# A change to a kernel

A Trainium2 kernel in raw Bass. Each change is traced through the code before it is run; then its result is given, and at the end why.

## The inputs

From the reference program:

~~~python
kernel_name = 'mk_prb_d1_jaxref_r4_76b4dd'
~~~

The reference program's inputs, by name, type and shape:

~~~text
L0_attn_x: float32 [4, 1024, 256]
L0_attn_Wb: float32 [256, 256]
L0_attn_init_A: float32 [256, 16]
L0_attn_init_B: float32 [16, 256]
L0_attn_ln_gamma: float32 [256]
L0_attn_ln_beta: float32 [256]
L0_attn_Wp: float32 [256, 256]
L0_ffn_router_w: float32 [32, 256]
L0_ffn_router_b: float32 [32]
L0_ffn_weights1: float32 [32, 256, 64]
L0_ffn_bias1: float32 [32, 64]
L0_ffn_weights2: float32 [32, 64, 256]
L0_ffn_bias2: float32 [32, 256]
~~~

## The kernel

This version passes the check below. Parts that the changes do not touch are left out, as marked.

~~~python
from contextlib import ExitStack
import concourse.bass as bass
from concourse import mybir
from concourse.alu_op_type import AluOpType as ALU
F32 = mybir.dt.float32
BF16 = mybir.dt.bfloat16
I32 = mybir.dt.int32
ACT = mybir.ActivationFunctionType
AX = mybir.AxisListType
P = 128
D = 256
KH = D // P
N = 4096
TILES = N // P
BATCHES = 4
TB = TILES // BATCHES
TG = TB // 2
GT = TG * P
R = 16
CHUNK = 64
CB = TB * P // CHUNK
CG = CB // 2
E = 32
# ... lines 24 to 26 left out
CLEARED = 12
# ... lines 28 to 31 left out
QUEUE = 8
LR = 0.01 * 2.0
SCALING = 2.0
EPS = 1e-5
PK = 1 << 12
EARLY = [("ident", P), ("w64", KH * 64), ("rb", E), ("edesc", E), ("wp", KH * D), ("a", KH * R), ("gb", KH * 2)]
LATE = [("eiota", E), ("icol", 1), ("ones", P), ("ntri", P), ("sh", 6 * P), ("blk", P), ("diag", GT),
# ... lines 39 to 41 left out
        self.at, self.k = at, 0
# ... lines 43 to 45 left out
def build(nc, x, early, late, wx, out):
    ctx = ExitStack()
    with ctx:
        def sb(name, shape, dt=F32):
            return ctx.enter_context(nc.sbuf_tensor(name, shape, dt))
        def sem(name):
            return ctx.enter_context(nc.semaphore(name))
# ... lines 53 to 57 left out
        l_sb = sb("l_sb", [P, sum(w for _, w in LATE)])
        col = {}
        for t, names in ((e_sb, EARLY), (l_sb, LATE)):
            at = 0
            for n, w in names:
                col[n] = t[:, at:at + w]
                at += w
# ... lines 65 to 72 left out
        shift = [col["sh"][:, i * P:(i + 1) * P] for i in range(6)]
        wpgt = sb("wpgt", [P, KH, D])
        gbn = sb("gbn", [P, KH, 2])
        ws = sb("ws", [2, D])
        bwa = sb("bwa", [P, KH, R])
        g1b1 = sb("g1b1", [P, 2, R])
        at2 = sb("at2", [P, D])
        ones_bf = sb("ones_bf", [P, P], BF16)
        ntri_bf = sb("ntri_bf", [P, P], BF16)
        reset2 = sb("reset2", [P, KH * 2 * R, CB])
        x_all = sb("x_all", [P, TILES, D])
        xn_all = sb("xn_all", [P, TILES, D])
        xt_all = sb("xt_all", [P, TILES // TG, KH, GT])
        aeff = sb("aeff", [P, 2, 2, D])
# ... lines 87 to 90 left out
        def before_xst(shape):
            size = 1
            for w in shape[1:]:
                size *= w
            view = shared[0:shape[0], used[0]:used[0] + size]
            used[0] += size
            assert used[0] <= KH * (N + P)
            names = "abcd"[:len(shape) - 1]
            return view.rearrange(f"p ({' '.join(names)}) -> p {' '.join(names)}", **dict(zip(names, shape[1:])))
        e_raw = before_xst([P, TILES, R])
        e_all = sb("e_all", [P, BATCHES, TB + 1, R])
        p_all = sb("p_all", [P, BATCHES, TB + 1, R])
        nr = sb("nr", [P, 2, TILES])
        sums = sb("sums", [P, 2, TILES])
        ms = sb("ms", [P, TILES, 2])
        r2 = sb("r2", [P, 2, TILES])
        zero = sb("zero", [P, 512], BF16)
        stats = sb("stats", [P, TB, 6])
        mv = sb("mv", [P, TB, 2])
        nrm = sb("nrm", [P, 4, TB])
        lg = before_xst([P, 3, TB, E])
        oh_all = sb("oh_all", [P, E, TILES], BF16)
        best = sb("best", [P, 2, TB])
        cin = before_xst([P, E, TILES])
        place = before_xst([P, E, TILES])
        squares = shared[:, used[0] - 2 * E * TILES:used[0]].rearrange("p (t d) -> p t d", d=D)
        reset = before_xst([P, E, TILES])
        rt = before_xst([P, 10, E])
        qi = sb("qi", [P, E], I32)
        vi = sb("vi", [P, 4, TILES], I32)
# ... lines 121 to 127 stand in the diff
        sraw = sb("sraw", [2, R, CB])
        sacc = sb("sacc", [2, R, CB])
        accm = before_xst([P, KH, 2, P])
        sqb = before_xst([P, 2, KH, P])
        saccm = sb("saccm", [2, 2, P])
        sqa = before_xst([P, 2, D])
        cols = sb("cols", [P, 6, 2])
        dnb = before_xst([P, 2, P])
        midm = before_xst([P, 2, GT])
        WX = KH * H + 1 + D
# ... lines 138 to 140 left out
        SLOTS = 4
        xs_s = xn_all[:, 0:SLOTS * TG, :].rearrange("p (s t) d -> p s t d", s=SLOTS)
        ps = ctx.enter_context(nc.psum_tensor("ps", [P, 8, 512], F32))
        x_in = [sem(f"x_in{g}") for g in range(TILES // TG)]
        early_in, late_in = sem("early_in"), sem("late_in")
        dv = sem("dv")
        pad_ok, wa_ps, w64_ok, made_ok, g1_ps, g1_ok = (sem(n) for n in ("pad_ok", "wa_ps", "w64_ok", "made_ok", "g1_ps", "g1_ok"))
        var_ok, dev_ok, nr_ok, lg_ps, lg_read, ep_ok, oh_ok = (sem(n) for n in ("var_ok", "dev_ok", "nr_ok", "lg_ps", "lg_read", "ep_ok", "oh_ok"))
        xn_ok, tr_ps, xt_ok = pair("xn_ok"), pair("tr_ps"), pair("xt_ok")
# ... lines 150 to 152 left out
        sq_ok, v2_ok, sd2_ok, eb_ok = sem("sq_ok"), sem("v2_ok"), sem("sd2_ok"), sem("eb_ok")
        sh_ps, q_ok, e_ok, acc_ps, macc_ok, acc_ok, accm_ok = (sem(n) for n in ("sh_ps", "q_ok", "e_ok", "acc_ps", "macc_ok", "acc_ok", "accm_ok"))
        at_ps, sqa_ok, sqb_ok, cb_ps, cb_ok, nsq_ps, nsq_ok = (sem(n) for n in ("at_ps", "sqa_ok", "sqb_ok", "cb_ps", "cb_ok", "nsq_ps", "nsq_ok"))
        tn_ok, nb_ps, beff_ok, aeff_ok, mid_ps, mid_ok = (sem(n) for n in ("tn_ok", "nb_ps", "beff_ok", "aeff_ok", "mid_ps", "mid_ok"))
        o_ps, o_read = pair("o_ps"), pair("o_read")
# ... lines 158 to 160 left out
        added = [sem(f"added{s}") for s in range(QUEUE)]
        stored = sem("stored")
        tr = [ps[:, 2 * s:2 * s + 2, :] for s in range(SLOTS)]
        lgp = [ps[:, 4 + i, :].rearrange("p (t c) -> p t c", t=TB) for i in range(2)]
        wa = ps[:, 6, 0:KH * R].rearrange("p (k r) -> p k r", k=KH)
        g1p = ps[:, 7, 0:2 * R].rearrange("p (k r) -> p k r", k=2)
        wsp = ps[0:2, 7, 256:512]
        rank = ps[:, 4:6, :].rearrange("p b n -> p (b n)")
        total = ps[:, 6:8, :].rearrange("p b n -> p (b n)")
        rowp = ps[0:1, 4, 0:256]
        shp = [ps[:, h, 0:TG * 96].rearrange("p (t g c) -> p t g c", t=TG, g=3) for h in range(2)]
        sp_ = ps[0:2, 0, :]
# ... lines 173 to 179 stand in the diff
        op = [ps[:, 4 + t // 2, (t % 2) * D:(t % 2 + 1) * D] for t in range(TB)]
        hp = [ps[0:H, s % BANKS, 0:P] for s in range(RING)]
        yp = [ps[:, BANKS + s % BANKS, 0:D] for s in range(RING)]
        x_v = x.rearrange("(t p) d -> p t d", p=P)
        out_v = out.rearrange("(t p) d -> p t d", p=P)
        xs_v = xs_dram.rearrange("(t p) d -> p t d", p=P)
        y_v = y_dram.rearrange("(i p) d -> p i d", p=P)
        ROUNDS = ITEMS // RING
# ... lines 188 to 193 stand in the diff
            for free in (*xst_ps, *y_ps, *y_ok):
# ... lines 195 to 200 stand in the diff
                    skip_runtime_bounds_check_because="the routing's minimum with E - 1 bounds them")
                return values
            def load_weights(i, s, expert):
                sync.wait_ge(y_ps[s], CREDIT + i)
# ... lines 205 to 213 left out
            sync.wait_ge(scattered, 16 * TILES)
            sync.wait_ge(acc_ps, 2)
            with sync.Fori(0, 2) as b:
                for s in range(SLOTS):
                    sync.wait_ge(xst_ps[s], CREDIT + b)
                    sync.dma_start(xs_s[:, s], xs_v[:, bass.ds((b * SLOTS + s) * TG, TG), :]).then_inc(xs_in[s], 16)
            with sync.Fori(1, ROUNDS) as i:
                experts = experts_of(i)
                for q in range(2):
                    for s in range(q * HALF, (q + 1) * HALF):
                        load_weights(i, s, experts[s])
# ... lines 225 to 233 stand in the diff
        def _(pool):
            clear = [(h_s[H:H + 1], 1.0),
                     (zero[:], 0.0), (p_all[:, :, 0], 0.0), (e_all[:, :, TB], 0.0), (qe[:, :, 0, R:], 0.0),
                     (macc[:, :, :, 0:1], 0.0), (sraw[:, :, 0:1], 0.0), (reset2[:], 1.0),
                     (reset2[:, :, 0:1], 0.0), (reset[:], 1.0), (reset[:, :, 0:1], 0.0), (ones_bf[:], 1.0)]
            for i, (what, value) in enumerate(clear):
                nc.gpsimd.memset(what, value).then_inc(pad_ok, 1)
                pool.wait_ge(pad_ok, i + 1)
            pool.wait_ge(early_in, 16)
            pool.wait_ge(late_in, 16)
            made = [nc.gpsimd.tensor_scalar(wpgt[:, k], wpt[:, k], gb[:, k, 0:1], None, ALU.mult) for k in range(KH)]
            made += [nc.gpsimd.tensor_scalar(gbn[:, :, 0], gb[:, :, 0], -1.0, None, ALU.mult),
                     nc.gpsimd.tensor_copy(gbn[:, :, 1], gb[:, :, 1]),
                     nc.gpsimd.tensor_scalar(at2[:], col["atrep"], SCALING, None, ALU.mult),
# ... lines 248 to 251 left out
            for t in range(TILES):
                pool.indirect_dma_start(xs_dram, bass.IndirectOffsetOnAxis(vi[:, 1, t:t + 1], axis=0),
                                        xn_all[:, t, :], None).then_inc(scattered, 16)
            pool.wait_ge(beff_ok, 6)
            for h in range(2):
                pool.wait_ge(o_ps[h], 2)
# ... lines 258 to 275 stand in the diff
            def keep_logits(b):
# ... lines 277 to 283 stand in the diff
                for h in range(2):
                    for t in range(b * TB + h * TG, b * TB + (h + 1) * TG):
                        last = nc.scalar.activation(xn_all[:, t], x_all[:, t], ACT.Identity, bias=nr[:, 1, t:t + 1],
                                                    scale=nr[:, 0, t:t + 1], accum_out=sums[:, 0, t:t + 1])
# ... lines 288 to 302 stand in the diff
                for t in range(TB):
# ... lines 304 to 311 stand in the diff
                    nc.scalar.activation(qe[:, h * TG:(h + 1) * TG, 1:3, R:], shp[h][:, :, 1:3, R:], ACT.Copy).then_inc(e_ok, 1)
                act.wait_ge(acc_ps, b + 1)
                if b:
                    act.wait_ge(acc_ok, b)
                for k in range(KH):
                    nc.scalar.activation(macc[:, k, :, 1:], accp[:, k, 0:(CB - 1) * 2 * R].rearrange("p (c r) -> p r c", r=2 * R), ACT.Copy)
                nc.scalar.activation(sraw[:, :, 1:], sp_[:, 0:(CB - 1) * 2 * R].rearrange("p (c r) -> p r c", r=2 * R)[:, 0:R, :],
                                     ACT.Copy).then_inc(macc_ok, 1)
                act.wait_ge(acc_ok, b + 1)
                for k in range(KH):
                    nc.scalar.activation(accm[:, k].rearrange("p h (r c) -> p h r c", c=CG),
                                         acc[:, k, 0:R, :].rearrange("p r (h c) -> p h r c", c=CG), ACT.Copy)
                nc.scalar.activation(saccm[:].rearrange("p h (r c) -> p h r c", c=CG),
                                     sacc[:].rearrange("p r (h c) -> p h r c", c=CG), ACT.Copy).then_inc(accm_ok, 1)
                for h in range(2):
                    act.wait_ge(at_ps, 2 * b + h + 1)
                    if b:
                        act.wait_ge(cb_ok, b)
                    nc.scalar.activation(sqa[:, h], atp[h], ACT.Square, accum_out=cols[:, 0, h:h + 1]).then_inc(sqa_ok, 1)
                act.wait_ge(nsq_ok, b + 1)
                nc.scalar.activation(cols[:, 3], cols[:, 2], ACT.Sqrt, scale=LR * LR).then_inc(tn_ok, 1)
            for b in range(3):
                updates(b)
            with act.Fori(0, 2) as b:
                for s in range(SLOTS):
                    act.wait_ge(xst_ps[s], CREDIT + b + 1)
                    nc.scalar.activation(xst[:, 1, bass.ds((b * SLOTS + s) * GT, GT)], tr[s][:, 1], ACT.Copy).then_inc(xst_ok[s], 1)
# ... lines 339 to 344 left out
        def _(dve):
# ... lines 346 to 349 left out
            def mine(instruction):
                instruction.then_inc(dv, 1)
                dve.wait_ge(dv, n())
            def norm(b):
                for t in range(TB):
                    if t % TG == 0:
                        dve.wait_ge(x_in[2 * b + t // TG], 16)
                    last = vec.bn_stats(stats[:, t], x_all[:, b * TB + t])
                mine(last)
                for t in range(TB):
                    last = vec.bn_aggr(mv[:, t], stats[:, t])
                mine(last)
                vec.tensor_scalar(nrm[:, 0], mv[:, :, 1], EPS, None, ALU.add).then_inc(var_ok, 1)
                dve.wait_ge(dev_ok, b + 1)
                mine(vec.reciprocal(nrm[:, 2], nrm[:, 1]))
                mine(vec.tensor_tensor(nrm[:, 3], nrm[:, 2], nrm[:, 2], ALU.mult))
                mine(vec.tensor_tensor(nrm[:, 3], nrm[:, 3], nrm[:, 0], ALU.mult))
                mine(vec.tensor_scalar(nrm[:, 3], nrm[:, 3], -0.5, 1.5, ALU.mult, ALU.add))
                now = slice(b * TB, (b + 1) * TB)
                mine(vec.tensor_tensor(nr[:, 0, now], nrm[:, 2], nrm[:, 3], ALU.mult))
                vec.scalar_tensor_tensor(nr[:, 1, now], mv[:, :, 0], -1.0, nr[:, 0, now], ALU.mult, ALU.mult).then_inc(nr_ok, 1)
            def choose(b):
                dve.wait_ge(lg_ps, b + 1)
                wide = lambda row: row.unsqueeze(1).broadcast_to([P, TB, E])
                deep = lambda number: number.unsqueeze(2).broadcast_to([P, TB, E])
                vec.tensor_tensor(lg[:, 0], lgp[b % 2][:, :, 0:E], wide(col["rb"]), ALU.add).then_inc(lg_read, 1)
                dve.wait_ge(lg_read, b + 1)
                mine(vec.tensor_reduce(best[:, 0], lg[:, 0], AX.X, ALU.max))
                mine(vec.tensor_tensor(lg[:, 1], lg[:, 0], deep(best[:, 0]), ALU.is_ge))
                mine(vec.tensor_tensor(lg[:, 2], lg[:, 1], wide(edesc), ALU.mult))
# ... lines 380 to 385 stand in the diff
            for k in range(KH):
                vec.tensor_scalar(w64[:, k, E:E + R], wa[:, k], gb[:, k, 0:1], None, ALU.mult)
                last = vec.tensor_scalar(bwa[:, k], wa[:, k], gb[:, k, 1:2], None, ALU.mult)
            last.then_inc(w64_ok, 1)
            for b in range(BATCHES):
                if b + 1 < BATCHES:
                    norm(b + 1)
# ... lines 393 to 418 stand in the diff
                    dve.wait_ge(sh_ps, 2 * b + h + 1)
                    for g in range(3):
                        t = b * TB + h * TG
                        last = vec.tensor_tensor(qe[:, h * TG:(h + 1) * TG, g, 0:R], shp[h][:, :, g, 0:R],
                                                 r2[:, 0, t:t + TG].unsqueeze(2).broadcast_to([P, TG, R]), ALU.mult)
                    last.then_inc(q_ok, 1)
            def sum_chunks(b):
                dve.wait_ge(macc_ok, b + 1)
                vec.tensor_tensor_scan(acc.rearrange("p k r c -> p (k r c)"), carry,
                                       macc[:].rearrange("p k r c -> p (k r c)"), 0.0, ALU.mult, ALU.add)
                vec.tensor_tensor_scan(sacc[:].rearrange("p r c -> p (r c)"), carry[0:2, 0:R * CB],
                                       sraw[:].rearrange("p r c -> p (r c)"), 0.0, ALU.mult, ALU.add).then_inc(acc_ok, 1)
                dve.wait_ge(acc_ok, b + 1)
                for h in range(2):
                    for k in range(KH):
                        v = acc[:, k, R:, h * CG:(h + 1) * CG]
                        last = vec.tensor_tensor(sqb[:, h, k].rearrange("p (r c) -> p r c", c=CG), v, v, ALU.mult)
                last.then_inc(sqb_ok, 1)
            def add_base(pairs):
                for q in pairs:
                    dve.wait_ge(base_ps, q + 1)
                    xo = x_all[:, 2 * q:2 * q + 2, :]
                    vec.tensor_tensor(xo, pairp[q % 4], xo, ALU.add).then_inc(base_added, 1)
            def mask(b, h):
# ... lines 443 to 448 stand in the diff
                    xo = x_all[:, b * TB + t:b * TB + t + 2, :]
                    last = vec.tensor_tensor(xo, ps[:, 4 + t // 2, :].rearrange("p (t d) -> p t d", t=2), xo, ALU.add)
                last.then_inc(o_read[h], 1)
            def norms(b):
                dve.wait_ge(cb_ps, b + 1)
                dve.wait_ge(sqa_ok, 2 * b + 2)
                vec.tensor_tensor(cols[:, 1], cbp, cols[:, 0], ALU.add).then_inc(cb_ok, 1)
# ... lines 456 to 458 left out
                mine(vec.tensor_scalar(cols[:, 4], cols[:, 3], 1e-6, None, ALU.add))
                mine(vec.reciprocal(cols[:, 5], cols[:, 4]))
                mine(vec.tensor_scalar(cols[:, 4], cols[:, 5], 1.0, -LR, ALU.min, ALU.mult))
                mine(vec.tensor_scalar(cols[:, 5], cols[:, 4], SCALING, None, ALU.mult))
                for h in range(2):
                    vec.tensor_scalar(dnb[:, h], ident, cols[:, 4, h:h + 1], None, ALU.mult)
                for h in range(2):
                    last = vec.scalar_tensor_tensor(aeff[:, b % 2, h], atp[h], cols[:, 5, h:h + 1], at2[:], ALU.mult, ALU.add)
                last.then_inc(aeff_ok, 1)
            def clipped_b(b):
                for h in range(2):
                    dve.wait_ge(nb_ps, 2 * b + h + 1)
                    for k in range(KH):
                        vec.tensor_tensor(beff[:, h, k].rearrange("p (r c) -> p r c", c=CG), acc[:, k, R:, h * CG:(h + 1) * CG],
                                          nbp[h].rearrange("p (r c) -> p r c", c=CG), ALU.mult).then_inc(dv, 1)
                    dve.wait_ge(dv, n(2))
                    vec.tensor_tensor(beff[:, h], beff[:, h], btrep, ALU.add).then_inc(beff_ok, 1)
            def step(b):
                apart(b)
# ... lines 478 to 483 left out
                    mask(b - 1, 0)
                    mask(b - 1, 1)
                norms(b)
# ... lines 487 to 499 stand in the diff
            mine(vec.tensor_copy(tiles, qi[:]))
            always = col["ones"][:, 0:E]
            vec.tensor_tensor_scan(cn, always, num, 0.0, ALU.mult, ALU.add).then_inc(dv, 1)
            vec.tensor_tensor_scan(ct, always, tiles, 0.0, ALU.mult, ALU.add).then_inc(dv, 1)
            dve.wait_ge(dv, n(2))
            mine(vec.tensor_tensor(off, cn, num, ALU.subtract))
            mine(vec.tensor_tensor(dist, ct, tiles, ALU.subtract))
            mine(vec.tensor_tensor(dist, dist, off, ALU.subtract))
# ... lines 508 to 515 stand in the diff
            dve.wait_ge(place_ok, 1)
            vec.tensor_tensor(vi[:, 3], vi[:, 1], vi[:, 2], ALU.add)
            mine(vec.tensor_scalar(cmp, ct, icol, None, ALU.is_le))
            mine(vec.tensor_reduce(item[:, 2:3], cmp, AX.X, ALU.add))
            mine(vec.tensor_scalar(item[:, 0:1], item[:, 2:3], float(E - 1), None, ALU.min))
            mine(vec.scalar_tensor_tensor(sel, eiota, item[:, 0:1], dist, ALU.is_equal, ALU.mult))
            mine(vec.tensor_reduce(item[:, 3:4], sel, AX.X, ALU.add))
# ... lines 523 to 528 stand in the diff
            clipped_b(0)
            add_base(range(6, 8))
            dve.wait_ge(item_ps, 1)
            vec.tensor_copy(item_row[:], rowp).then_inc(row_ok, 1)
            step(1)
            step(2)
            with dve.Fori(0, 2) as b:
                for s in range(SLOTS):
                    dve.wait_ge(xst_ps[s], CREDIT + b + 1)
                    vec.tensor_copy(xst[:, 0, bass.ds((b * SLOTS + s) * GT, GT)], tr[s][:, 0]).then_inc(xst_ok[s], 1)
            with dve.Fori(0, ROUNDS) as i:
                for s in range(RING):
                    dve.wait_ge(y_ps[s], CREDIT + i + 1)
                    if s % HALF == 0:
                        dve.wait_ge(y_out[s // HALF], CREDIT + 16 * i)
# ... lines 544 to 552 stand in the diff
                pe.sem_inc(free, CREDIT)
            mm = nc.tensor.matmul
            pe.wait_ge(early_in, 16)
            for m in range(KH):
                for k in range(KH):
                    last = mm(wa[:, m], wp[:, k, m * P:(m + 1) * P], a_w[:, k], start=(k == 0), stop=(k == KH - 1))
            last.then_inc(wa_ps, 1)
            def transpose_group(s, rows, done):
                for t in range(TG):
# ... lines 562 to 567 stand in the diff
                    if b:
                        pe.wait_ge(xt_ok[h], 2 * b)
                    transpose_group(h, xn_all[:, b * TB + h * TG:b * TB + (h + 1) * TG], tr_ps[h])
                pe.wait_ge(w64_ok, 1)
                if b > 1:
                    pe.wait_ge(ep_ok, b - 1)
                for h in range(2):
                    pe.wait_ge(xt_ok[h], 2 * b + 2)
                    for t in range(TG):
                        for k in range(KH):
                            last = mm(lgp[b % 2][:, h * TG + t], xt_all[:, 2 * b + h, k, t * P:(t + 1) * P], w64[:, k], start=(k == 0), stop=(k == KH - 1))
                last.then_inc(lg_ps, 1)
                if b == 1:
                    pe.wait_ge(made_ok, MADE)
                    for k in range(KH):
                        mm(g1p[:, 0], ones, w64[:, k, E:E + R], start=(k == 0), stop=(k == KH - 1))
                    for k in range(KH):
                        mm(g1p[:, 1], ones, bwa[:, k], start=(k == 0), stop=(k == KH - 1))
                    for k in range(KH):
# ... lines 587 to 592 stand in the diff
            oh = oh_all[:].rearrange("p e t -> p (e t)")
            for c in range(2):
                mm(total[:, c * 512:(c + 1) * 512], ones_bf[:], oh[:, c * 512:(c + 1) * 512], start=True, stop=True)
# ... lines 596 to 617 stand in the diff
                pe.wait_ge(e_ok, 2 * b + 2)
                mm(sp_, zero[:, 0:2], zero[:, 0:512], start=True, stop=False)
                for t in range(TB):
                    g = 1 if t == 0 else 0
                    rhs = qe[:, t, g:]
                    cols_ = slice((2 * t - 1 + g) * 2 * R, (2 * t + 2) * 2 * R)
                    for k in range(KH):
                        mm(accp[:, k, cols_], xn_all[:, b * TB + t, k * P:(k + 1) * P], rhs, start=False, stop=(t == TB - 1))
                    last = mm(sp_[:, cols_], ms[:, b * TB + t], rhs, start=False, stop=(t == TB - 1))
                last.then_inc(acc_ps, 1)
            def updates_of_a(b):
                pe.wait_ge(accm_ok, b + 1)
                for h in range(2):
                    for k in range(KH):
                        mm(atp[h], accm[:, k, h], wpgt[:, k], start=(k == 0), stop=False)
                    mm(atp[h], saccm[:, h], ws[:], start=False, stop=True).then_inc(at_ps, 1)
            def squares_of_b(b):
                pe.wait_ge(sqb_ok, b + 1)
                pe.wait_ge(sqa_ok, 2 * b + 2)
                for h in range(2):
                    for k in range(KH):
                        last = mm(cbp[:, h:h + 1], sqb[:, h, k], ones[:, 0:1], start=(k == 0), stop=(k == KH - 1))
                last.then_inc(cb_ps, 1)
            def base(b, tiles):
                for t in tiles:
                    h = t // TG
                    if t % TG == 0:
                        pe.wait_ge(o_read[h], b)
                    for k in range(KH):
                        mm(op[t], xt_all[:, 2 * b + h, k, (t % TG) * P:(t % TG + 1) * P], wbt[:, k], start=(k == 0 and t % 2 == 0), stop=False)
            def early_base(pairs):
                for q in pairs:
                    if q == 0:
                        pe.wait_ge(counted, 1)
                    if q >= 4:
                        pe.wait_ge(base_added, q - 3)
                    for t in range(2 * q, 2 * q + 2):
                        for k in range(KH):
                            last = mm(pairp[q % 4][:, t % 2], xt_all[:, t // TG, k, (t % TG) * P:(t % TG + 1) * P], wbt[:, k],
                                      start=(k == 0), stop=(k == KH - 1))
                    last.then_inc(base_ps, 1)
            def mid(b, halves=range(2)):
                for h in halves:
                    if h == 0 and b == 0:
                        pe.wait_ge(base_added, TB)
                    if h == 0 and b == 1:
                        pe.wait_ge(o_read[1], 1)
                    pe.wait_ge(beff_ok, 2 * b + h + 1)
                    for k in range(KH):
                        last = mm(midp[b < EARLY_BASE][h], beff[:, h, k], xt_all[:, 2 * b + h, k], start=(k == 0), stop=(k == KH - 1))
                    last.then_inc(mid_ps, 1)
            def lora(b, tiles):
                for t in tiles:
                    h = t // TG
                    if t % TG == 0:
                        pe.wait_ge(mid_ok, 2 * b + h + 1)
                        if b == 1:
                            pe.wait_ge(o_read[h], b)
                    last = mm(op[t], midm[:, h, (t % TG) * P:(t % TG + 1) * P], aeff[:, b % 2, h],
                              start=(b < EARLY_BASE and t % 2 == 0), stop=(t % 2 == 1))
                    if t % TG == TG - 1:
                        last.then_inc(o_ps[h], 1)
            def common_factor(b):
                pe.wait_ge(cb_ok, b + 1)
                mm(nsqp, blk, cols[:, 1], start=True, stop=True).then_inc(nsq_ps, 1)
            def factors_of_b(b):
# ... lines 684 to 693 stand in the diff
            common_factor(0)
            early_base(range(5, 7))
            factors_of_b(0)
            early_base(range(7, 8))
# ... lines 698 to 702 left out
            for b in (1, 2):
                shifts(b)
                mid(b - 1, range(0, 1))
                sums_of_chunks(b)
                mid(b - 1, range(1, 2))
                if b == 1:
                    pe.wait_ge(row_ok, 1)
                lora(b - 1, range(0, 4))
                updates_of_a(b)
                squares_of_b(b)
                lora(b - 1, range(4, 6))
# ... lines 714 to 724 stand in the diff
            for s in range(SLOTS):
                pe.wait_ge(xst_ok[s], CREDIT + 4)
            pe.wait_ge(pad_ok, CLEARED + 1)
            def first_tokens(i, s, count):
# ... lines 729 to 732 left out
            def first_layer(i, s, first_token):
                pe.wait_ge(w_in[s], 16 * (i + 1))
                for k in range(KH):
                    last = mm(hp[s], w_s[:, s, k * H:(k + 1) * H], xst[:, k, bass.ds(first_token, P)], start=(k == 0), stop=(k == KH - 1))
                last.then_inc(h_ps[s], 1)
            def second_layer(i, s):
# ... lines 739 to 744 left out
                mm(yp[s], h_s[:, s], w_s[0:H + 1, s, KH * H + 1:], start=True, stop=True).then_inc(y_ps[s], 1)
# ... lines 746 to 763 left out
            base(2, range(0, 2))
            shifts(3)
            base(2, range(2, 4))
            sums_of_chunks(3)
            base(2, range(4, 8))
            updates_of_a(3)
            mid(2)
            squares_of_b(3)
            lora(2, range(0, 2))
# ... lines 773 to 781 stand in the diff
    import concourse.bacc as bacc
    from concourse.bass_utils import run_bass_kernel_spmd
    f = lambda a: np.ascontiguousarray(np.asarray(a))
# ... lines 785 to 787 left out
    shifts = [(k == P - 1) & (m == 0), (k == m - 1) & (m <= CHUNK), (k == m - 1) & (m > CHUNK),
              (k == m + 1) & (m < CHUNK), (k == m + 1) & (m >= CHUNK), (k == 0) & (m == P - 1)]
    router, b_t = f(L0_ffn_router_w).T, f(L0_attn_init_B).T
    parts = {
        "ident": eye,
        "w64": halves(np.concatenate([router, np.zeros((D, R), np.float32), b_t], 1)),
# ... lines 794 to 802 left out
        "sh": np.concatenate(shifts, 1),
# ... lines 804 to 810 left out
    pack = lambda names: np.concatenate([parts[n].astype(np.float32) for n, _ in names], 1)
    w1 = f(L0_ffn_weights1).reshape(E, KH, P, H).transpose(0, 2, 1, 3).reshape(E, P, KH * H)
    below = lambda parts: np.concatenate([*parts, np.zeros((E, P - sum(p.shape[1] for p in parts), parts[0].shape[2]), np.float32)], 1)
    b1 = below([f(L0_ffn_bias1)[:, :, None]])
    w2 = below([f(L0_ffn_weights2), f(L0_ffn_bias2)[:, None, :]])
    arrays = {"x": f(L0_attn_x).reshape(N, D), "early": pack(EARLY), "late": pack(LATE), "wx": np.concatenate([w1, b1, w2], 2)}
    nc = bacc.Bacc("TRN2", target_bir_lowering=False, num_devices=1)
    args = [nc.dram_tensor(n, list(a.shape), F32, kind="ExternalInput").ap() for n, a in arrays.items()]
    out = nc.dram_tensor("out", [N, D], F32, kind="ExternalOutput").ap()
# ... lines 820 to 822 left out
~~~

## The check

Each version is built for the chip and then run in the instruction-level simulator with its race detector on. The run must end, and the outputs must be finite and agree with the reference within bounds. A version can fail by a data race, a semaphore race, a deadlock, NaN or inf, wrong values, a read of memory that it has not written, or a refusal by the build. The simulator fills memory that was never written with NaN and refuses most reads of bytes that still belong to an earlier tile.

## Change 1, to the kernel above

~~~diff
--- before.py
+++ after.py
@@ -121,7 +121,7 @@
         item = sb("item", [P, 4])
         item_row = sb("item_row", [1, 2 * P], I32)
         tmp2 = before_xst([P, 3, TILES])
-        tmp_e = lg.rearrange("p a t e -> p (a t e)")[:, 0:TILES * R].rearrange("p (t r) -> p t r", r=R)
+        tmp_e = before_xst([P, TILES, R])
         qe = sb("qe", [P, TB, 3, 2 * R])
         macc = sb("macc", [P, KH, 2 * R, CB])
         acc = cin.rearrange("p (k a) (b c) -> p k (a b) c", k=KH, c=CB)
@@ -173,7 +173,7 @@
         accp = ps[:, 2:4, :]
         atp = [ps[:, 0, 0:D], ps[:, 1, 0:D]]
         cbp, nsqp = ps[:, 1, 256:258], ps[:, 1, 258:260]
-        nbp = [ps[:, h, 384:512] for h in range(2)]
+        nbp = [ps[:, 2 + h, 384:512] for h in range(2)]
         midp = [ps[:, 2, :], ps[:, 3, :]]
         midp = [midp, [ps[:, 6, :], ps[:, 7, :]]]
         pairp = [ps[:, 4 + q, :].rearrange("p (t d) -> p t d", t=2) for q in range(4)]
@@ -188,6 +188,10 @@
         HALF = RING // 2
         def group(b, h):
             return bass.ds(b * TB + h * TG, TG)
+        GATHER_ORDER = [*range(2 * TB, TILES), *range(0, 2 * TB)]
+        def gathered(t):
+            at = GATHER_ORDER.index(t)
+            return added[at % QUEUE], 16 * (at // QUEUE + 1)
         block = ctx.enter_context(nc.Block())
         @block.sync
         def _(sync):
@@ -195,6 +199,8 @@
                 sync.sem_inc(free, CREDIT)
             for g in range(TILES // TG):
                 sync.dma_start(x_all[:, g * TG:(g + 1) * TG, :], x_v[:, g * TG:(g + 1) * TG, :]).then_inc(x_in[g], 16)
+                if g == 4:
+                    sync.dma_start(l_sb[:], late).then_inc(late_in, 16)
             def experts_of(i):
                 _, values = nc.values_load_multi_w_load_instructions(
                     item_row[0:1, bass.ds(i * RING, RING)], engines=[mybir.EngineType.SP], min_val=0, max_val=E - 1,
@@ -225,9 +231,12 @@
                     store_half(i - 1, q)
             for q in range(2):
                 store_half(ROUNDS - 1, q)
-            for g in range(TILES // TG):
-                for t in range(g * TG, (g + 1) * TG):
-                    sync.wait_ge(added[t % QUEUE], 16 * (t // QUEUE + 1))
+            for g in (4, 5, 0, 1, 2, 3, 6, 7):
+                if g < 4:
+                    for t in range(g * TG, (g + 1) * TG):
+                        sync.wait_ge(*gathered(t))
+                else:
+                    sync.wait_ge(o_read[g % 2], g // 2 + 1)
                 sync.dma_start(out_v[:, g * TG:(g + 1) * TG, :], x_all[:, g * TG:(g + 1) * TG, :]).then_inc(stored, 16)
             sync.wait_ge(stored, 16 * (TILES // TG))
         @block.gpsimd
@@ -258,18 +267,16 @@
             nc.gpsimd.memset(xst[:, :, N:], 0.0).then_inc(pad_ok, 1)
             for q in range(2):
                 pool.wait_ge(y_out[q], CREDIT + 16 * ROUNDS)
-            for t in range(TILES):
-                if t % TG == 0:
-                    pool.wait_ge(o_read[t // TG % 2], t // TB + 1)
-                if t >= QUEUE:
-                    pool.wait_ge(added[t % QUEUE], 16 * (t // QUEUE))
+            for h in range(2):
+                pool.wait_ge(o_read[h], 2)
+            for at, t in enumerate(GATHER_ORDER):
+                if at >= QUEUE:
+                    pool.wait_ge(added[at % QUEUE], 16 * (at // QUEUE))
                 pool.indirect_dma_start(x_all[:, t, :], None, y_dram, bass.IndirectOffsetOnAxis(vi[:, 3, t:t + 1], axis=0),
-                                        compute_op=ALU.add).then_inc(added[t % QUEUE], 16)
+                                        compute_op=ALU.add).then_inc(added[at % QUEUE], 16)
         @block.scalar
         def _(act):
             act.dma_start(e_sb[:], early).then_inc(early_in, 16)
-            act.wait_ge(x_in[TILES // TG // 2], 16)
-            act.dma_start(l_sb[:], late).then_inc(late_in, 16)
             def deviation(b):
                 act.wait_ge(var_ok, b + 1)
                 nc.scalar.activation(nrm[:, 1], nrm[:, 0], ACT.Sqrt).then_inc(dev_ok, 1)
@@ -277,7 +284,9 @@
                 act.wait_ge(lg_read, b + 1)
                 nc.scalar.activation(e_raw[:, b * TB:(b + 1) * TB], lgp[b % 2][:, :, E:E + R], ACT.Copy)
                 nc.scalar.activation(p_all[:, b, 1:], lgp[b % 2][:, :, E + R:], ACT.Copy).then_inc(ep_ok, 1)
-            act.wait_ge(pad_ok, CLEARED)
+            def second_deviation(b0, b1):
+                act.wait_ge(v2_ok, 1 if b0 == 0 else 2)
+                nc.scalar.activation(ms[:, b0 * TB:b1 * TB, 1], tmp2[:, 2, b0 * TB:b1 * TB], ACT.Sqrt).then_inc(sd2_ok, 1)
             deviation(0)
             for b in range(BATCHES):
                 act.wait_ge(nr_ok, b + 1)
@@ -288,15 +297,19 @@
                     last.then_inc(xn_ok[h], 1)
                 if b + 1 < BATCHES:
                     deviation(b + 1)
+                for h in range(2):
+                    act.wait_ge(tr_ps[h], b + 1)
+                    nc.scalar.activation(xt_all[:, 2 * b + h, 1], tr[h][:, 1], ACT.Copy).then_inc(xt_ok[h], 1)
+                if b == 1:
+                    act.wait_ge(pad_ok, CLEARED)
                 if b:
                     keep_logits(b - 1)
                 if b == 2:
                     act.wait_ge(g1_ps, 1)
                     nc.scalar.activation(g1b1[:], g1p, ACT.Copy)
                     nc.scalar.activation(ws[:], wsp, ACT.Copy).then_inc(g1_ok, 1)
-                for h in range(2):
-                    act.wait_ge(tr_ps[h], b + 1)
-                    nc.scalar.activation(xt_all[:, 2 * b + h, 1], tr[h][:, 1], ACT.Copy).then_inc(xt_ok[h], 1)
+                if b == BATCHES - 1:
+                    second_deviation(0, BATCHES - 1)
                 if b:
                     act.wait_ge(sq_ok, b)
                 act.wait_ge(xn_ok[1], b + 1)
@@ -304,8 +317,7 @@
                     last = nc.scalar.activation(squares[:, t], xn_all[:, b * TB + t], ACT.Square, accum_out=sums[:, 1, b * TB + t:b * TB + t + 1])
                 last.then_inc(sq_ok, 1)
             keep_logits(BATCHES - 1)
-            act.wait_ge(v2_ok, 1)
-            nc.scalar.activation(ms[:, :, 1], tmp2[:, 2], ACT.Sqrt).then_inc(sd2_ok, 1)
+            second_deviation(BATCHES - 1, BATCHES)
             def updates(b):
                 for h in range(2):
                     act.wait_ge(q_ok, 2 * b + h + 1)
@@ -380,6 +392,27 @@
                 mine(vec.tensor_reduce(best[:, 1], lg[:, 2], AX.X, ALU.max))
                 vec.tensor_tensor(oh_all[:, :, b * TB:(b + 1) * TB].rearrange("p e t -> p t e"), lg[:, 2], deep(best[:, 1]),
                                   ALU.is_equal).then_inc(oh_ok, 1)
+            def errors(b0, b1):
+                tiles, last_one = slice(b0 * TB, b1 * TB), b1 == BATCHES
+                wide = lambda v: v[:, tiles].unsqueeze(2).broadcast_to([P, (b1 - b0) * TB, R])
+                mean, raw, work, dev = ms[:, tiles, 0], e_raw[:, tiles], tmp_e[:, tiles], ms[:, tiles, 1]
+                dve.wait_ge(sq_ok, b1)
+                vec.tensor_scalar(mean, sums[:, 0, tiles], 1.0 / D, None, ALU.mult).then_inc(dv, 1)
+                vec.tensor_scalar(tmp2[:, 0, tiles], sums[:, 1, tiles], 1.0 / D, EPS, ALU.mult, ALU.add).then_inc(dv, 1)
+                dve.wait_ge(dv, n(2))
+                mine(vec.tensor_tensor(tmp2[:, 1, tiles], mean, mean, ALU.mult))
+                vec.tensor_tensor(tmp2[:, 2, tiles], tmp2[:, 0, tiles], tmp2[:, 1, tiles], ALU.subtract).then_inc(v2_ok, 1)
+                dve.wait_ge(sd2_ok, 1 + last_one)
+                mine(vec.reciprocal(r2[:, 0, tiles], dev))
+                mine(vec.scalar_tensor_tensor(r2[:, 1, tiles], mean, -1.0, r2[:, 0, tiles], ALU.mult, ALU.mult))
+                dve.wait_ge(g1_ok, 1)
+                dve.wait_ge(ep_ok, b1)
+                vec.tensor_tensor(raw, raw, wide(r2[:, 0]), ALU.mult).then_inc(dv, 1)
+                vec.tensor_tensor(work, wide(r2[:, 1]), g1b1[:, 0].unsqueeze(1).broadcast_to([P, (b1 - b0) * TB, R]), ALU.mult).then_inc(dv, 1)
+                dve.wait_ge(dv, n(2))
+                mine(vec.tensor_tensor(work, raw, work, ALU.add))
+                vec.tensor_tensor(e_all[:, b0:b1, 0:TB], work.rearrange("p (b t) r -> p b t r", t=TB),
+                                  g1b1[:, 1].unsqueeze(1).unsqueeze(1).broadcast_to([P, b1 - b0, TB, R]), ALU.add).then_inc(eb_ok, 1)
             norm(0)
             dve.wait_ge(early_in, 16)
             dve.wait_ge(wa_ps, 1)
@@ -393,26 +426,11 @@
                 for h in range(2):
                     dve.wait_ge(tr_ps[h], b + 1)
                     vec.tensor_copy(xt_all[:, 2 * b + h, 0], tr[h][:, 0]).then_inc(xt_ok[h], 1)
-                choose(b)
-            dve.wait_ge(sq_ok, BATCHES)
-            vec.tensor_scalar(ms[:, :, 0], sums[:, 0], 1.0 / D, None, ALU.mult).then_inc(dv, 1)
-            vec.tensor_scalar(tmp2[:, 0], sums[:, 1], 1.0 / D, EPS, ALU.mult, ALU.add).then_inc(dv, 1)
-            dve.wait_ge(dv, n(2))
-            mine(vec.tensor_tensor(tmp2[:, 1], ms[:, :, 0], ms[:, :, 0], ALU.mult))
-            vec.tensor_tensor(tmp2[:, 2], tmp2[:, 0], tmp2[:, 1], ALU.subtract).then_inc(v2_ok, 1)
-            dve.wait_ge(sd2_ok, 1)
-            mine(vec.reciprocal(r2[:, 0], ms[:, :, 1]))
-            mine(vec.scalar_tensor_tensor(r2[:, 1], ms[:, :, 0], -1.0, r2[:, 0], ALU.mult, ALU.mult))
-            wide = lambda v: v.unsqueeze(2).broadcast_to([P, TILES, R])
-            same = lambda v: v.unsqueeze(1).broadcast_to([P, TILES, R])
-            dve.wait_ge(g1_ok, 1)
-            dve.wait_ge(ep_ok, BATCHES)
-            vec.tensor_tensor(e_raw, e_raw, wide(r2[:, 0]), ALU.mult).then_inc(dv, 1)
-            vec.tensor_tensor(tmp_e, wide(r2[:, 1]), same(g1b1[:, 0]), ALU.mult).then_inc(dv, 1)
-            dve.wait_ge(dv, n(2))
-            mine(vec.tensor_tensor(tmp_e, e_raw, tmp_e, ALU.add))
-            vec.tensor_tensor(e_all[:, :, 0:TB], tmp_e.rearrange("p (b t) r -> p b t r", b=BATCHES),
-                              g1b1[:, 1].unsqueeze(1).unsqueeze(1).broadcast_to([P, BATCHES, TB, R]), ALU.add).then_inc(eb_ok, 1)
+                if b:
+                    choose(b - 1)
+                if b == BATCHES - 1:
+                    errors(0, b)
+            choose(BATCHES - 1)
             carry = reset2[:].rearrange("p a c -> p (a c)")
             def apart(b):
                 for h in range(2):
@@ -443,6 +461,9 @@
                 dve.wait_ge(mid_ps, 2 * b + h + 1)
                 vec.tensor_tensor(midm[:, h], midp[b < EARLY_BASE][h], diag, ALU.mult).then_inc(mid_ok, 1)
             def add_up(b, h):
+                if b >= 2:
+                    for t in range(b * TB + h * TG, b * TB + (h + 1) * TG):
+                        dve.wait_ge(*gathered(t))
                 dve.wait_ge(o_ps[h], b + 1)
                 for q in range(TG // 2):
                     t = h * TG + 2 * q
@@ -487,13 +508,13 @@
                 add_up(b - 1, 0)
                 clipped_b(b)
                 add_up(b - 1, 1)
+            apart(0)
             flat = lambda t: t.rearrange("p e t -> p (e t)")
             dve.wait_ge(rank_ps, 1)
             mine(vec.tensor_tensor_scan(flat(cin[:]), flat(reset[:]), total, 0.0, ALU.mult, ALU.add))
             vec.tensor_tensor(flat(place[:]), rank, flat(cin[:]), ALU.add).then_inc(counted, 1)
             dve.wait_ge(counted, 1)
-            apart(0)
-            tiles, cn, ct, off, dist, pack, cmp, sel = (rt[:, i] for i in range(8))
+            tiles, cn, ct, off, dist, pack, cmp, sel, found = (rt[:, i] for i in range(9))
             num = cin[:, :, TILES - 1]
             mine(vec.tensor_scalar(qi[:], num, float(P - 1), None, ALU.add))
             mine(vec.tensor_scalar(qi[:], qi[:], 7, 7, ALU.arith_shift_right, ALU.logical_shift_left))
@@ -508,8 +529,8 @@
             mine(vec.scalar_tensor_tensor(pack, dist, float(PK), off, ALU.mult, ALU.add))
             mine(vec.tensor_tensor(place[:], place[:], pack.unsqueeze(2).broadcast_to([P, E, TILES]), ALU.add))
             mine(vec.tensor_tensor(place[:], place[:], oh_all[:], ALU.mult))
-            mine(vec.tensor_reduce(tmp2[:, 0], place[:].rearrange("p e t -> p t e"), AX.X, ALU.add))
-            mine(vec.tensor_copy(vi[:, 0], tmp2[:, 0]))
+            mine(vec.tensor_reduce(found, place[:].rearrange("p e t -> p t e"), AX.X, ALU.add))
+            mine(vec.tensor_copy(vi[:, 0], found))
             vec.tensor_scalar(vi[:, 1], vi[:, 0], PK - 1, None, ALU.bitwise_and).then_inc(place_ok, 1)
             vec.tensor_scalar(vi[:, 2], vi[:, 0], 12, None, ALU.arith_shift_right).then_inc(dv, 1)
             dve.wait_ge(dv, n())
@@ -523,6 +544,7 @@
             mine(vec.tensor_tensor(item[:, 2:3], icol, item[:, 3:4], ALU.subtract))
             vec.tensor_scalar(item[:, 1:2], item[:, 2:3], float(N), None, ALU.min).then_inc(item_ok, 1)
             sum_chunks(0)
+            errors(BATCHES - 1, BATCHES)
             add_base(range(0, 4))
             norms(0)
             add_base(range(4, 6))
@@ -544,9 +566,9 @@
                     vec.tensor_scalar(y_s[:, s], yp[s], 0.0, None, ALU.max).then_inc(y_ok[s], 1)
             step(3)
             mask(3, 0)
+            add_up(3, 0)
             mask(3, 1)
-            for h in range(2):
-                add_up(3, h)
+            add_up(3, 1)
         @block.tensor
         def _(pe):
             for free in xst_ok:
@@ -562,6 +584,19 @@
                     for k in range(KH):
                         last = nc.tensor.transpose(tr[s][:, k, t * P:(t + 1) * P], rows[:, t, k * P:(k + 1) * P], ident)
                 last.then_inc(done, 1)
+            def shifts(b):
+                pe.wait_ge(eb_ok, 1 + (b == BATCHES - 1))
+                if b:
+                    pe.wait_ge(aeff_ok, b)
+                for h in range(2):
+                    t0, t1 = h * TG, (h + 1) * TG
+                    p_b, e_b = p_all[:, b], e_all[:, b]
+                    mm(shp[h][:, :, 0, 0:R], shift[0], p_b[:, t0:t1], start=True, stop=False)
+                    mm(shp[h][:, :, 1, 0:R], shift[1], p_b[:, t0 + 1:t1 + 1], start=False, stop=False)
+                    mm(shp[h][:, :, 2, 0:R], shift[2], p_b[:, t0 + 1:t1 + 1], start=False, stop=False)
+                    mm(shp[h][:, :, 1, R:], shift[3], e_b[:, t0:t1], start=False, stop=False)
+                    mm(shp[h][:, :, 2, R:], shift[4], e_b[:, t0:t1], start=False, stop=False)
+                    mm(shp[h][:, :, 2, R:], shift[5], e_b[:, t0 + 1:t1 + 1], start=False, stop=True).then_inc(sh_ps, 1)
             for b in range(BATCHES):
                 for h in range(2):
                     pe.wait_ge(xn_ok[h], b + 1)
@@ -587,6 +622,7 @@
                         last = mm(wsp, gbn[:, k], wpt[:, k], start=(k == 0), stop=(k == KH - 1))
                     last.then_inc(g1_ps, 1)
             pe.wait_ge(pad_ok, CLEARED)
+            shifts(0)
             pe.wait_ge(oh_ok, BATCHES)
             pe.wait_ge(ep_ok, BATCHES)
             pe.wait_ge(g1_ok, 1)
@@ -596,22 +632,9 @@
             for c in range(2):
                 last = mm(rank[:, c * 512:(c + 1) * 512], ntri_bf[:], oh[:, c * 512:(c + 1) * 512], start=True, stop=True)
             last.then_inc(rank_ps, 1)
-            def shifts(b):
-                pe.wait_ge(eb_ok, 1)
+            def sums_of_chunks(b):
                 if b:
                     pe.wait_ge(beff_ok, 2 * b)
-                for h in range(2):
-                    t0, t1 = h * TG, (h + 1) * TG
-                    p_b, e_b = p_all[:, b], e_all[:, b]
-                    mm(shp[h][:, :, 0, 0:R], shift[0], p_b[:, t0:t1], start=True, stop=False)
-                    mm(shp[h][:, :, 1, 0:R], shift[1], p_b[:, t0 + 1:t1 + 1], start=False, stop=False)
-                    mm(shp[h][:, :, 2, 0:R], shift[2], p_b[:, t0 + 1:t1 + 1], start=False, stop=False)
-                    mm(shp[h][:, :, 1, R:], shift[3], e_b[:, t0:t1], start=False, stop=False)
-                    mm(shp[h][:, :, 2, R:], shift[4], e_b[:, t0:t1], start=False, stop=False)
-                    mm(shp[h][:, :, 2, R:], shift[5], e_b[:, t0 + 1:t1 + 1], start=False, stop=True).then_inc(sh_ps, 1)
-            def sums_of_chunks(b):
-                if b > 1:
-                    pe.wait_ge(mid_ok, 2 * b - 2)
                 for k in range(KH):
                     mm(accp[:, k], zero[:, 0:P], zero[:, 0:512], start=True, stop=False)
                 pe.wait_ge(q_ok, 2 * b + 2)
@@ -684,10 +707,8 @@
                 pe.wait_ge(aeff_ok, b + 1)
                 for h in range(2):
                     mm(nbp[h], ones, dnb[:, h], start=True, stop=True).then_inc(nb_ps, 1)
-            shifts(0)
-            early_base(range(0, 1))
             sums_of_chunks(0)
-            early_base(range(1, 4))
+            early_base(range(0, 4))
             updates_of_a(0)
             early_base(range(4, 5))
             squares_of_b(0)
@@ -714,11 +735,10 @@
                 common_factor(b)
                 lora(b - 1, range(6, 8))
                 factors_of_b(b)
-            pe.wait_ge(beff_ok, 6)
-            for h in range(2):
-                pe.wait_ge(o_read[h], 2)
+            left_by = [(aeff_ok, 3), (beff_ok, 6), (o_read[0], 2), (o_read[1], 2)]
             with pe.Fori(0, 2) as b:
                 for s in range(SLOTS):
+                    pe.wait_ge(*left_by[s])
                     pe.wait_ge(xs_in[s], 16 * (b + 1))
                     pe.wait_ge(xst_ok[s], CREDIT + 2 * b)
                     transpose_group(s, xs_s[:, s], xst_ps[s])
@@ -773,9 +793,12 @@
             common_factor(3)
             lora(2, range(2, 8))
             factors_of_b(3)
-            base(3, range(0, 8))
-            mid(3)
-            lora(3, range(0, 8))
+            base(3, range(0, 4))
+            mid(3, range(0, 1))
+            base(3, range(4, 8))
+            lora(3, range(0, 4))
+            mid(3, range(1, 2))
+            lora(3, range(4, 8))
 def kernel(L0_attn_x, L0_attn_Wb, L0_attn_init_A, L0_attn_init_B, L0_attn_ln_gamma, L0_attn_ln_beta, L0_attn_Wp,
            L0_ffn_router_w, L0_ffn_router_b, L0_ffn_weights1, L0_ffn_bias1, L0_ffn_weights2, L0_ffn_bias2):
     import numpy as np
~~~

### Trace

1. The hunks in order.
 - `tmp_e`: from an alias of `lg` to its own piece of `shared`, [P, 32, 16].
 - `nbp`: from banks 0/1 to banks 2/3, columns 384:512.
 - `GATHER_ORDER`, `gathered`: tiles 16..31 first, then 0..15, over semaphores `added`.
 - Sync: `late` is loaded after x group 4, and the output groups are stored in another order.
 - Pool: accumulating gathers follow the new order after `o_read[h]` reaches 2.
 - ACT: `late` load removed, `pad_ok` wait moved to b == 1, `xt_all` copies moved ahead of `keep_logits`, and `second_deviation` called for tiles 0..23 and then 24..31.
 - DVE: `errors(b0, b1)` split in two calls, `choose` one batch later, `apart(0)` before the rank scan, `found` = `rt[:, 8]`, `errors(3, 4)` after `sum_chunks(0)`, and the last adds reordered.
 - PE: `shifts` defined earlier and `shifts(0)` before the counts, the `mid_ok` wait dropped, the `beff_ok` wait moved to `sums_of_chunks`, `left_by` per slot, and the tail of batch 3 interleaved.

2. Space in `shared`, limit `KH * (N + P)` = 8448 elements. The printed pieces are 512 + 768 + 1024 + 1024 + 1024 + 320 + 96 + 512 (new `tmp_e`) + 512 + 512 + 512 + 256 + 1024 = 8096. That is within the assertion by 352 elements, counting printed calls only. `found` has E = 32 columns for TILES = 32, and `rt` has ten rows, so index 8 exists.

3. Does the first `errors` call meet its waits? At DVE trip b = 3 it needs `sq_ok` 3, raised by ACT at the end of trip 2. It then raises `v2_ok` to 1. ACT at trip 3 runs `keep_logits(2)`, which needs `lg_read` 3 from `choose(2)`, called on DVE just before `errors(0, 3)`. ACT then meets `second_deviation(0, 3)`, waits `v2_ok` 1, and raises `sd2_ok` to 1. `ep_ok` is 3 by then, and `g1_ok` came at trip 2. So `eb_ok` reaches 1.

4. Do the earlier trips of the reordered loop close a cycle? At trip 1, ACT issues `deviation(2)` before its `tr_ps` waits, so `norm(2)` on DVE gets `dev_ok` 3. DVE then copies and calls `choose(0)`, which needs `lg_ps` 1 from PE trip 0. `keep_logits(0)` follows with `ep_ok` 1, and PE trip 2 wants `ep_ok` 1. Trip 2 repeats this with `choose(1)` and `lg_ps` 2; PE posts that, then `g1_ps`, without needing `ep_ok`. Trip 3 wants `ep_ok` 2 on PE, given by `keep_logits(1)` in ACT trip 2. Every value arrives.

5. Moved waits before the counts. The old DVE code waited for all four `sq_ok` before writing `cin`, which overlaps `squares`. Now DVE reaches the scan through `rank_ps`; PE posts it after `pe.wait_ge(ep_ok, BATCHES)`, and ACT raises that fourth count after its squares of batch 3. The Trainium skill's PSUM page calls the ScalarE queue strict FIFO, so the squares precede it. `shifts(0)` writes banks 0 and 1, whose transposes were released by `xt_ok[h]` 8, waited for in PE's logits of batch 3.

6. ACT after the loop: `keep_logits(BATCHES - 1)` needs `lg_read` 4. DVE calls `choose(3)` right after the loop with `lg_ps` 4, so it passes. The next ACT line is `second_deviation(BATCHES - 1, BATCHES)`. Its wait is `act.wait_ge(v2_ok, 1 if b0 == 0 else 2)`, with b0 = 3, so 2. Only after it do `for b in range(3): updates(b)` run on ACT.

7. Who raises `v2_ok` to 2? Only `errors` increments it, once per call, and it is called in two places: `errors(0, b)` inside the loop and `errors(BATCHES - 1, BATCHES)`. The second stands after `sum_chunks(0)` in DVE's order. Between `choose(BATCHES - 1)` and it DVE runs `apart(0)`, the rank scan, the routing arithmetic and the `place_ok` and `item_ok` parts.

8. Does DVE get past `sum_chunks(0)`? Its first line is `dve.wait_ge(macc_ok, b + 1)`, so 1. The increment is `.then_inc(macc_ok, 1)` on the `sraw` copy in ACT's `updates(0)`. That stands behind ACT's wait for `v2_ok` 2 from step 6. The cycle is:
 - ACT waits for `v2_ok` 2, from DVE's `errors(3, 4)`.
 - DVE waits for `macc_ok` 1 ahead of `errors(3, 4)`, from ACT's `updates(0)`.

9. Could another path raise either? PE cannot: `sums_of_chunks(0)` waits `e_ok` 2, which is also posted in `updates(0)`, so `acc_ps` stays 0. `macc_ok` has one increment among the printed lines. ACT's body from `second_deviation` to the calls of `updates` is printed whole, as are the statements that DVE runs from `choose(3)` through `errors(3, 4)`. The engines have one instruction stream each, as the architecture page of the Trainium skill says, so neither can step over its wait. In the old code, all of the `v2_ok` and `sd2_ok` exchange preceded `updates`, so the cycle was not there.

10. Does DVE at least reach that wait? `apart(0)` needs `sh_ps` 1 and 2, from `shifts(0)` with `eb_ok` 1. `rank_ps` needs `oh_ok` 4 and `ep_ok` 4, both met. The following steps wait on DVE's own `dv` and on `counted` and `place_ok`, its own increments. So DVE arrives at `macc_ok`, and ACT at `v2_ok`, on every schedule.

11. Remaining places. `nbp` in banks 2/3: `factors_of_b(b)` follows `aeff_ok` b + 1, after ACT's `macc` reads. The next `sums_of_chunks` waits `beff_ok` 2b, which covers DVE's read of `nbp`. With batches 2 and 3 in `midp[False]`, `mid(2)` follows `updates_of_a(3)`, whose `accm_ok` 4 covers the bank reads. `factors_of_b(3)` follows `lora(2, range(2, 8))`, whose `mid_ok` 6 means `mask` has read both banks. `mid(3, range(0, 1))` waits `beff_ok` 7. `left_by` pairs slot 0 with `aeff_ok`, slot 1 with `beff_ok`, and slots 2 and 3 with `o_read`, matching the last readers of each bank pair.

12. The gathers. `gathered(16)` gives `added[0]` 16 and `gathered(0)` gives position 16, `added[0]` 48. Pool issues position 8 only after `added[0]` 16, so each semaphore has one transfer in flight. `add_up(2, h)` waits the gathers of its own tiles before writing them, so the two additions to `x_all` are ordered. None of this is reached.

13. Weighing: no race, unwritten read or space fault was found ahead of the cycle. The cycle of steps 6 to 8 rests on printed lines alone and holds on every schedule. The forecast is that ACT, DVE and then PE stop for ever in the early part of the kernel, before any output is stored.

Verdict before the run: it deadlocks (chance of passing: 2 in 100).

### Result

The version deadlocked.

~~~text
DeadlockException: Deadlock detected!
simulate(): machine quiescent with 66 timeline(s) still parked — deadlock:
  core 0 I-1168: parked on SemWait { wait: SyncWait { sync_type: semaphore, id: 147, ant_name: Some("macc_ok"), wait_mode: sem_ge_imm, wait_value: Some(1), wait_reg: None }, receive_overhead_ns: 7 }
  core 0 I-1708: parked on SemWait { wait: SyncWait { sync_type: semaphore, id: 145, ant_name: Some("e_ok"), wait_mode: sem_ge_imm, wait_value: Some(2), wait_reg: None }, receive_overhead_ns: 29 }
[cut]
~~~

## Trying a fix

Steps 6 to 8 found it: `macc_ok` parked at 1 is DVE in `sum_chunks(0)`; `e_ok` parked at 2 is PE, as step 9 expected. The cut message shows no `v2_ok` wait. With ACT's order kept, DVE must raise `v2_ok` to 2 before waiting for ACT's `updates(0)`.

~~~diff
--- before.py
+++ after.py
@@ -544,6 +544,6 @@
             mine(vec.tensor_tensor(item[:, 2:3], icol, item[:, 3:4], ALU.subtract))
             vec.tensor_scalar(item[:, 1:2], item[:, 2:3], float(N), None, ALU.min).then_inc(item_ok, 1)
+            errors(BATCHES - 1, BATCHES)
             sum_chunks(0)
-            errors(BATCHES - 1, BATCHES)
             add_base(range(0, 4))
             norms(0)
~~~

`errors(3, 4)` then needs only `sq_ok` 4, `sd2_ok` 2, `g1_ok` and `ep_ok` 4, all available before `updates(0)`, so ACT, PE and DVE proceed. No count or space total changes, and `tmp2`, `tmp_e` and `e_raw` lie apart from `acc`. The remaining risk is a fault in the later parts that the deadlock hid: banks 2 and 3, `left_by`, the gathers or the tail. Step 11 and step 12 found none, but some lines there are left out. Chance of passing: 85 in 100.

The patched version passed the check.

The run confirms that raising `v2_ok` to 2 ahead of `sum_chunks(0)` ends the deadlock; the patched version was not run on a chip. The patch cures the fault and keeps the split. With the call there, ACT cannot begin `updates(0)` until DVE has passed the routing arithmetic. The call could also stand right after `choose(BATCHES - 1)`, which was not run.

## Why change 1 failed

The deciding rule comes from the code: each engine meets its waits in program order, so an increment that the other engine waits for must not stand behind work that the other engine does only after that wait. Before the change the `v2_ok` and `sd2_ok` exchange was complete on both engines before `updates` and `sum_chunks` began. The Trainium skill's page on hangs names unsatisfiable semaphore waits as a cause, so a chip would hang too (not run).

The trace in hindsight. The forecast was right. Steps 6 to 8 decided it, and they hold; step 9 also foresaw the PE's wait for `e_ok` 2. The recount agrees: 8096 of 8448 elements in `shared`, `added[0]` 16 and 48.

Step 11 assumed that batches 2 and 3 use `midp[False]`; the value of `EARLY_BASE` is not printed, though the calls of `base` for 2 and 3 suggest it. Step 2 counted printed pieces only.

The failing run stops before the later stores, gathers and bank reuse, so it settles none of them. The patched version keeps those lines, and its check raised nothing against steps 11 and 12; for a chip that is not run.

To carry over. When a two-engine exchange is split and one half moves later on one engine, list what that engine now waits for beforehand, and check that none of it depends, directly or through a third engine, on work that the partner does only after its own wait in the exchange.
